# A change to a kernel

A Trainium2 kernel in Tile. Each change is traced through the code before it is run; then its result is given, and at the end why.

## The inputs

From the reference program:

~~~python
kernel_name = 'mk_decoder_postln_d1_seqx_r4_25ef60'
~~~

The reference program's inputs, by name, type and shape:

~~~text
x: float32 [32, 256, 256]
ctx_1024: float32 [32, 256, 256]
L0_attn_W_in: float32 [1024, 256]
L0_attn_b_in: float32 [1024]
L0_attn_conv_w: float32 [512, 1, 3]
L0_attn_conv_b: float32 [512]
L0_attn_W_x: float32 [96, 512]
L0_attn_W_dt: float32 [512, 64]
L0_attn_b_dt: float32 [512]
L0_attn_A_log: float32 [512, 16]
L0_attn_W_out: float32 [256, 512]
L0_attn_b_out: float32 [256]
L0_xattn_w_q: float32 [256, 256]
L0_xattn_b_q: float32 [256]
L0_xattn_w_k: float32 [256, 256]
L0_xattn_b_k: float32 [256]
L0_xattn_w_v: float32 [256, 256]
L0_xattn_b_v: float32 [256]
L0_xattn_w_o: float32 [256, 256]
L0_xattn_b_o: float32 [256]
L0_ffn_w1: float32 [8, 256, 704]
L0_ffn_w3: float32 [8, 256, 704]
L0_ffn_w2: float32 [8, 704, 256]
~~~

## The kernel

This version passes the check below. Lines that stand in the diff are not repeated here, as marked.

~~~python
from contextlib import ExitStack
import concourse.bass as bass
import concourse.tile as tile
from concourse import mybir
from concourse.masks import make_identity
from concourse._compat import with_exitstack
F32 = mybir.dt.float32
AF = mybir.ActivationFunctionType
ALU = mybir.AluOpType
AX = mybir.AxisListType
PSUM = bass.MemoryType.PSUM
DRAM = bass.MemoryType.DRAM
P = 128
B, L, D = 32, 256, 256
DI, NS, DTR = 512, 16, 64
NDC = DI // P
CHUNK = 64
NL = 8
DL = 16
NQ = NS // NL
GB = 2
STRIP = DL * GB
# ... lines 23 to 34 stand in the diff
    nc = tc.nc
    cpool = ctx.enter_context(tc.tile_pool(name="const", bufs=1))
    dram = ctx.enter_context(tc.tile_pool(name="dram", bufs=1, space=DRAM))
    ident = cpool.tile([P, P], F32, name="ident")
    make_identity(nc, ident)
    power = cpool.tile([P, 2, 1], F32, name="power")
    nc.gpsimd.memset(power, -0.5)
    x2d = dram.tile([B, L, D], F32, name="x2d")
    def layernorm(pool, tiles):
        n = len(tiles)
        mv = pool.tile([P, n, 2], F32, tag="ln_mv", name="ln_mv")
        for i, t in enumerate(tiles):
            st = pool.tile([P, 6], F32, tag="ln_st", name="ln_st")
# ... lines 48 to 59 stand in the diff
                t, t, AF.Identity, bias=off[:, i, :], scale=rstd[:, i, :]
            )
    with ExitStack() as ph:
        ph.enter_context(tc.manual_schedule())
        wp = ph.enter_context(tc.tile_pool(name="w", bufs=1))
        keep = ph.enter_context(tc.tile_pool(name="keep", bufs=1))
# ... lines 66 to 78 stand in the diff
            nc.sync.dma_start(xs[b], a["x"][b].rearrange("(t p) d -> p t d", p=P))
        def load_ctx(b):
            cts[b] = unit2.tile([P, 2, L], F32, tag="ctxT", name=f"ctxT_{b}")
            nc.sync.dma_start(cts[b], a["ctxT"][b].rearrange("(k p) t -> p k t", p=P))
        load_x(0)
        def weight(name, rows, cols):
            t = wp.tile([P, rows // P, cols], F32, name=name)
            nc.sync.dma_start(t, a[name].rearrange("(k p) c -> p k c", p=P))
            return t
        def column(name, cols):
            t = wp.tile([P, cols], F32, name=name)
            nc.sync.dma_start(t, a[name])
            return t
        def row(name):
            t = wp.tile([P, D], F32, name=name)
            nc.sync.dma_start(t, a[name].partition_broadcast(P))
            return t
        w_in = weight("w_in", D, 2 * DI)
        b_in = column("b_in", 2 * NDC)
        conv_w = column("conv_w", NDC * 3)
        conv_b = column("conv_b", NDC)
        w_x = weight("w_x", DI, DTR + 2 * NS)
        w_dt = wp.tile([DTR, DI], F32, name="w_dt")
        nc.sync.dma_start(w_dt, a["w_dt"])
        b_dt = column("b_dt", NDC)
        a_neg = wp.tile([P, NJ, GB, NDC * NQ], F32, name="a_neg")
        src = a["a_log"].rearrange("(j r g) (k n) -> j g k r n", r=DL, g=GB, n=NL)
        for k in range(NDC * NQ):
            for j in range(NJ):
                for g in range(GB):
                    nc.sync.dma_start(a_neg[:, j, g, k : k + 1], src[j, g, k].unsqueeze(2))
        nc.scalar.activation(a_neg, a_neg, AF.Exp)
        nc.vector.tensor_scalar_mul(a_neg, a_neg, -1.0)
        b_out = row("b_out")
        w_k = weight("w_k", D, NG * P)
        b_k = column("b_k", NG)
        w_v = weight("w_v", D, D)
        w_out = weight("w_out", DI, D)
        w_q = weight("w_q", D, NG * P)
# ... lines 118 to 124 stand in the diff
        taps = keep.tile([P, NDC * 3, P], F32, name="taps")
        for i in range(NDC * 3):
            nc.vector.tensor_scalar_mul(taps[:, i, :], ident, conv_w[:, i : i + 1])
        das = []
        for i in range(3):
            t = keep.tile([P, GB, NQ, L], F32, name=f"da_{i}")
            nc.gpsimd.memset(t, 0.0)
            das.append(t)
        sel_y = keep.tile([P, GB, STRIP], F32, name="sel_y")
        nc.gpsimd.memset(sel_y, 0.0)
        for g in range(GB):
            at = sel_y[:, g].rearrange("p (r g) -> p g r", g=GB)[:, g]
            nc.gpsimd.memset(at, 1.0)
            for base, sign in ((0, 1), (NL - 1, -1)):
                nc.gpsimd.affine_select(
                    out=at,
                    in_=at,
                    compare_op=ALU.is_ge,
                    fill=0.0,
                    base=base,
                    pattern=[[-sign * NL, DL]],
                    channel_multiplier=sign,
                )
        sel_b = keep.tile([DTR + NS, NQ, P], F32, name="sel_b")
        nc.gpsimd.memset(sel_b, 0.0)
        nc.gpsimd.affine_select(
            out=sel_b.rearrange("k q (r n) -> k q r n", n=NL),
            in_=sel_b.rearrange("k q (r n) -> k q r n", n=NL),
            compare_op=ALU.not_equal,
            fill=1.0,
            base=-DTR,
            pattern=[[-NL, NQ], [0, DL], [-1, NL]],
            channel_multiplier=1,
        )
        v = keep.tile([P, 2, H, 32], F32, name="v")
        nc.gpsimd.memset(v, 0.0)
# ... lines 161 to 166 stand in the diff
        nc.vector.tensor_copy(bv, b_v.to_broadcast([P, 2, P]))
        ps = bank("ps_bv")
        for k in range(2):
            nc.tensor.matmul(ps[:, :D], bv[:, k, :], w_o[:, k, :], start=(k == 0), stop=(k == 1))
        nc.vector.tensor_tensor(b_o, ps[:, :D], b_o, ALU.add)
        def transposes(src):
            ps = bank("ps_tr").rearrange("p (k t n) -> p k t n", k=2, t=2)
            for k in range(2):
                for t in range(2):
                    nc.tensor.transpose(ps[:, k, t, :], src[:, t, k * P : (k + 1) * P], ident)
            return ps.rearrange("p k t n -> p k (t n)")
        def product(name, lefts, rights, halves=2):
            ps = bank(name).rearrange("p (j n) -> p j n", j=2)
            for j in range(halves):
                terms = list(zip(lefts(j), rights(j)))
                for k, (l, r) in enumerate(terms):
                    nc.tensor.matmul(
                        ps[:, j, :], l, r, start=(k == 0), stop=(k == len(terms) - 1)
                    )
# ... lines 186 to 198 stand in the diff
                    "ps_in",
                    lambda j: [
                        w_in[:, k, (2 * m2 + j) * P : (2 * m2 + j + 1) * P] for k in range(2)
# ... lines 202 to 213 stand in the diff
            sress[b] = sres
            for c in range(NDC):
                m = NDC + c
# ... lines 217 to 222 stand in the diff
                    lambda j: [taps[:, 3 * (2 * c2 + j) + k, :] for k in range(3)],
                    lambda j: [xpad[:, 2 * c2 + j, k : k + L] for k in range(3)],
                )
# ... lines 226 to 238 stand in the diff
                nc.tensor.matmul(
                    ps[:R], w_x[:, k, :], u[:, k, :], start=(k == 0), stop=(k == NDC - 1)
                )
# ... lines 242 to 251 stand in the diff
                    lambda j: [w_dt[:, (2 * c2 + j) * P : (2 * c2 + j + 1) * P]],
                    lambda j: [xp[:DTR]],
                )
                for c2 in range(2)
# ... lines 256 to 278 stand in the diff
            nc.sync.dma_start(dds[b][1].rearrange("(c p) t -> p c t", p=P), u)
            load_c(b)
        loads, c_bcs, b_bcs, das_of, bus, hs = {}, {}, {}, {}, {}, {}
        def load_step(i):
            b, k = divmod(i, NBLK)
            t = ldp.tile([P, 2, GB, L], F32, tag="ld", name=f"ld_{b}_{k}")
            for s in range(2):
                src = dds[b][s, k * STRIP : (k + 1) * STRIP].rearrange("(r g) t -> r (g t)", g=GB)
                nc.sync.dma_start(
                    t[:, s].rearrange("p g t -> p (g t)"),
                    src.unsqueeze(1).to_broadcast([DL, NL, GB * L]),
                )
            loads[i] = t
        def load_c(b):
            t = unit2.tile([P, NQ, L], F32, tag="c_bc", name=f"c_bc_{b}")
            for q in range(NQ):
                src = bcds[b][q * NL : (q + 1) * NL]
                nc.sync.dma_start(t[:, q], src.unsqueeze(0).to_broadcast([DL, NL, L]))
            c_bcs[b] = t
        def spread_b(b):
            t = ps_bu.tile([P, NQ, L], F32, tag="b_bc", name=f"b_bc_{b}")
            xp = xps.pop(b)
            for q in range(NQ):
                nc.tensor.matmul(
                    t[:, q, :], sel_b[:, q, :], xp[: DTR + NS], start=True, stop=True
                )
            b_bcs[b] = t
        def decay(i):
            k = i % NBLK
            c, j = k // NJ, k % NJ
            da = das_of[i] = das[i % len(das)]
            for g in range(GB):
                for q in range(NQ):
                    nc.scalar.activation(
                        da[:, g, q].rearrange("p (k t) -> p k t", t=CHUNK)[:, :, 1:],
                        loads[i][:, 0, g].rearrange("p (k t) -> p k t", t=CHUNK)[:, :, 1:],
                        AF.Exp,
                        scale=a_neg[:, j, g, c * NQ + q : c * NQ + q + 1],
                    )
        def inject(i):
            bu = bus[i] = ps_bu.tile([P, GB, NQ, L], F32, tag="bu", name="bu")
            nc.vector.tensor_tensor(
                bu,
                loads.pop(i)[:, 1].unsqueeze(2).to_broadcast([P, GB, NQ, L]),
                b_bcs[i // NBLK].unsqueeze(1).to_broadcast([P, GB, NQ, L]),
                ALU.mult,
            )
        def recur(i):
            h = hs[i] = hp.tile([P, GB, NQ, L], F32, tag="h", name="h")
            nc.vector.tensor_tensor_scan(
                h.rearrange("p g q t -> p (g q t)"),
                das_of.pop(i).rearrange("p g q t -> p (g q t)"),
                bus.pop(i).rearrange("p g q t -> p (g q t)"),
                0.0,
                op0=ALU.mult,
                op1=ALU.add,
            )
        def weigh(i):
            c_bc = c_bcs[i // NBLK].unsqueeze(1).to_broadcast([P, GB, NQ, L])
            nc.gpsimd.tensor_tensor(hs[i], hs[i], c_bc, ALU.mult)
        def reduce(i):
            y = bank("y")[:, :L]
            for g in range(GB):
                for q in range(NQ):
                    for j in range(NJ):
                        nc.tensor.matmul(
                            y[32 * j : 32 * j + 32, :],
                            sel_y[:, g, :],
                            hs[i - NJ + 1 + j][:, g, q, :],
                            start=(g == 0 and q == 0),
                            stop=(g == GB - 1 and q == NQ - 1),
                            tile_position=(0, 32 * j),
                            skip_group_check=True,
                        )
            for j in range(NJ):
                del hs[i - j]
            return y
        def gate(i, y):
            b, c = i // NBLK, i % NBLK // NJ
            if c == 0:
                ygs[b] = unit1.tile([P, NDC, L], F32, tag="yg", name=f"yg_{b}")
            nc.vector.tensor_tensor(ygs[b][:, c, :], y, sress[b][:, c, :], ALU.mult)
# ... lines 361 to 366 stand in the diff
                lambda t: [w_out[:, k, :] for k in range(NDC)],
            )
            def project(w, src, g2):
                return product(
                    "ps_qk",
                    lambda j: [w[:, k, (2 * g2 + j) * P : (2 * g2 + j + 1) * P] for k in range(2)],
                    lambda j: [src[:, k, :] for k in range(2)],
                )
            def biased(dst, bias, pss):
                for g in range(NG):
                    nc.scalar.activation(
                        dst[:, g, :], pss[g // 2][:, g % 2], AF.Identity, bias=bias[:, g : g + 1]
                    )
            pss = [project(w_k, ctxT, g2) for g2 in range(2)]
# ... lines 381 to 411 stand in the diff
                for t in range(2):
                    for j in range(4):
                        r = 32 * j
                        nc.tensor.matmul(
                            ss[j][:, t, :],
                            left[r : r + 32, g, t * P : (t + 1) * P],
                            right[r : r + 32, g, :],
                            start=True,
                            stop=True,
# ... lines 421 to 431 stand in the diff
                for j in range(2):
                    for t in range(2):
                        nc.tensor.transpose(ps[:, j, t, :], mpad[:, t, 2 * g2 + j, :], ident)
                pss.append(ps)
            yield
            for g2, ps in enumerate(pss):
                q2 = qT[:, 2 * g2 : 2 * g2 + 2, :]
# ... lines 439 to 456 stand in the diff
                            stop=(k == 1),
# ... lines 458 to 473 stand in the diff
                nc.vector.reciprocal(rec, o[:, :, :, DK : DK + 1])
                nc.vector.tensor_tensor(
                    att[:, :, g2 * HH : (g2 + 1) * HH, :],
                    o[:, :, :, :DK],
# ... lines 478 to 547 stand in the diff
                load_ctx(b)
                spread_b(b)
            if i + AHEAD < STEPS:
                load_step(i + AHEAD)
            if i + 2 < STEPS:
                decay(i + 2)
# ... lines 554 to 675 stand in the diff
        p = np.zeros((H, 32) + w.shape[1:], w.dtype)
        p[:, :DK] = w.reshape((H, DK) + w.shape[1:])
        return p
    def columns(v):
        v = v.reshape(-1, P, int(np.prod(v.shape[1:], dtype=int)))
        return v.transpose(1, 0, 2).reshape(P, -1)
    b_k = heads(i["L0_xattn_b_k"])
    b_k[:, DK] = 1.0
    return {
        "x": i["x"],
        "ctxT": i["ctx_1024"].transpose(0, 2, 1),
        "w_in": i["L0_attn_W_in"].T,
        "b_in": columns(i["L0_attn_b_in"]),
        "conv_w": columns(i["L0_attn_conv_w"]),
        "conv_b": columns(i["L0_attn_conv_b"]),
        "w_x": i["L0_attn_W_x"].T,
        "w_dt": i["L0_attn_W_dt"].T,
        "b_dt": columns(i["L0_attn_b_dt"]),
        "a_log": columns(i["L0_attn_A_log"]),
        "w_out": i["L0_attn_W_out"].T,
        "b_out": i["L0_attn_b_out"],
        "w_q": heads(i["L0_xattn_w_q"]).reshape(NG * P, D).T,
        "b_q": columns(heads(i["L0_xattn_b_q"]).reshape(-1)),
        "w_k": heads(i["L0_xattn_w_k"]).reshape(NG * P, D).T,
        "b_k": columns(b_k.reshape(-1)),
        "w_v": i["L0_xattn_w_v"].T,
        "b_v": i["L0_xattn_b_v"],
        "w_o": i["L0_xattn_w_o"].T,
        "b_o": i["L0_xattn_b_o"],
        "w1": i["L0_ffn_w1"],
        "w3": i["L0_ffn_w3"],
        "w2": i["L0_ffn_w2"],
    }
def kernel(**inputs):
    import numpy as np
    import concourse.bacc as bacc
    from concourse.bass_utils import run_bass_kernel_spmd
    nc = bacc.Bacc("TRN2", target_bir_lowering=False, num_devices=1)
    arrays, aps = {}, {}
    for name, v in _laid_out({k: np.asarray(v) for k, v in inputs.items()}).items():
        v = np.ascontiguousarray(v)
        arrays[f"in_{name}"] = v
        aps[name] = nc.dram_tensor(
            f"in_{name}", v.shape, mybir.dt.from_np(v.dtype), kind="ExternalInput"
        ).ap()
    out = nc.dram_tensor("out", (B, L, D), F32, kind="ExternalOutput").ap()
    with tile.TileContext(nc) as tc:
        decoder_kernel(tc, aps, out)
    r = run_bass_kernel_spmd(nc, [arrays], core_ids=[0])
    return r.results[0]["out"]
~~~

## The check

Each version is built for the chip and then run in the instruction-level simulator with its race detector on. The run must end, and the outputs must be finite and agree with the reference within bounds. A version can fail by a data race, a semaphore race, a deadlock, NaN or inf, wrong values, a read of memory that it has not written, or a refusal by the build. The simulator fills memory that was never written with NaN and refuses most reads of bytes that still belong to an earlier tile. Tile gives a tile its slot at its first write; tiles of one tag take their slots in the order in which the code first writes them, while other ready work may be reordered; a deadlock over slots is found when the kernel is built. The race detector takes semaphore waits and drains, with what follows from them, as order. Queue order serves between TensorE's matmuls and transposes, except in the row-tile case below; on another engine it does not order a compute instruction's write after an earlier compute instruction's read, whatever the distance. It also counts as data races, when nothing orders them, two engines on one PSUM bank and 32-partition quadrant, reads included; two matmuls from different row tiles of one tiling mode into one bank and quadrant; and two Pool instructions in which different Q7 cores both read or both write the same 16 partitions, the cores being counted from each operand's start partition. A wait on an engine's compute instruction covers its earlier compute instructions. Most reads of SBUF or PSUM bytes last written under another tensor's name are refused, padding included.

## Change 1, to the kernel above

~~~diff
--- before.py
+++ after.py
@@ -23,12 +23,17 @@
 NBLK = DI // STRIP
 NJ = P // STRIP
 STEPS = B * NBLK
-AHEAD = 5
+AHEAD = 4
+HBUFS = 6
+RING = 5
 H, DK = 16, 16
 NG = 4
 E, FF = 8, 704
 NFC = 6
 CT = L // E
+GE = P // CT
+UNITS = B // GE * (E // 2)
+LAG = 6
 EPS = 1e-5
 @with_exitstack
 def decoder_kernel(ctx: ExitStack, tc: tile.TileContext, a: dict, out: bass.AP):
@@ -48,12 +53,14 @@
             nc.vector.bn_stats(st, t)
             nc.vector.bn_aggr(mv[:, i, :], st)
         yield
+        yield
         rstd = pool.tile([P, n, 1], F32, tag="ln_rstd", name="ln_rstd")
         nc.gpsimd.tensor_scalar_add(rstd, mv[:, :, 1:2], EPS)
         nc.gpsimd.tensor_tensor(rstd, rstd, power[:, :n, :], ALU.pow)
         off = pool.tile([P, n, 1], F32, tag="ln_off", name="ln_off")
         nc.gpsimd.tensor_tensor(off, mv[:, :, 0:1], rstd, ALU.mult)
         nc.gpsimd.tensor_scalar_mul(off, off, -1.0)
+        yield
         yield
         for i, t in enumerate(tiles):
             nc.scalar.activation(
@@ -66,13 +73,15 @@
         unit1 = ph.enter_context(tc.tile_pool(name="unit1", bufs=1))
         unit2 = ph.enter_context(tc.tile_pool(name="unit2", bufs=2))
         unit3 = ph.enter_context(tc.tile_pool(name="unit3", bufs=3))
-        esp = ph.enter_context(tc.tile_pool(name="esp", bufs=6))
+        esp = ph.enter_context(tc.tile_pool(name="esp", bufs=4))
+        halves = ph.enter_context(tc.tile_pool(name="halves", bufs=2))
+        fw = ph.enter_context(tc.tile_pool(name="fw", bufs=3))
         ldp = ph.enter_context(tc.tile_pool(name="ldp", bufs=AHEAD + 1))
-        hp = ph.enter_context(tc.tile_pool(name="hp", bufs=7))
+        hp = ph.enter_context(tc.tile_pool(name="hp", bufs=HBUFS))
         small = ph.enter_context(tc.tile_pool(name="small", bufs=4))
         bcd = ph.enter_context(tc.tile_pool(name="bcd", bufs=2, space=DRAM))
         ps_bu = ph.enter_context(tc.tile_pool(name="ps_bu", bufs=1, space=PSUM))
-        ps_mm = ph.enter_context(tc.tile_pool(name="ps_mm", bufs=5, space=PSUM))
+        ps_mm = ph.enter_context(tc.tile_pool(name="ps_mm", bufs=RING, space=PSUM))
         xs, cts = {}, {}
         def load_x(b):
             xs[b] = unit3.tile([P, 2, D], F32, tag="x", name=f"x_{b}")
@@ -118,7 +127,7 @@
         b_q = column("b_q", NG)
         w_o = weight("w_o", D, D)
         b_o = row("b_o")
-        b_v = column_v = wp.tile([P, 2, 1], F32, name="b_v")
+        b_v = wp.tile([P, 2, 1], F32, name="b_v")
         nc.sync.dma_start(b_v, a["b_v"].rearrange("(k p o) -> p k o", p=P, o=1))
         xpad = keep.tile([P, NDC, L + 2], F32, name="xpad")
         nc.gpsimd.memset(xpad[:, :, :2], 0.0)
@@ -161,6 +170,15 @@
         nc.gpsimd.memset(v[:, :, :, DK : DK + 1], 1.0)
         mpad = keep.tile([P, 2, NG, P], F32, name="mpad")
         nc.gpsimd.memset(mpad, 0.0)
+        live = 0
+        def take(n):
+            nonlocal live
+            while live + n > RING:
+                yield
+            live += n
+        def done(n):
+            nonlocal live
+            live -= n
         def bank(name):
             return ps_mm.tile([P, 2 * L], F32, tag="mm", name=name)
         bv = unit1.tile([P, 2, P], F32, tag="xT", name="bv")
@@ -186,13 +204,12 @@
             return ps
         xps, dds, sress, bcds, ygs = {}, {}, {}, {}, {}
         def pre(b):
+            yield from take(1)
             ps = transposes(xs[b])
             yield
             xT = unit1.tile([P, 2, L], F32, tag="xT", name=f"xT_{b}")
             nc.scalar.copy(xT, ps)
-            nc.gpsimd.tensor_tensor(
-                xs[b], xs[b], b_out.unsqueeze(1).to_broadcast([P, 2, D]), ALU.add
-            )
+            done(1)
             yield
             def project(m2):
                 return product(
@@ -202,12 +219,18 @@
                     ],
                     lambda j: [xT[:, k, :] for k in range(2)],
                 )
+            yield from take(2)
             pss = [project(m2) for m2 in range(2)]
             yield
+            nc.gpsimd.tensor_tensor(
+                xs[b], xs[b], b_out.unsqueeze(1).to_broadcast([P, 2, D]), ALU.add
+            )
             for c in range(NDC):
                 nc.scalar.activation(
                     xpad[:, c, 2:], pss[c // 2][:, c % 2], AF.Identity, bias=b_in[:, c : c + 1]
                 )
+            done(2)
+            yield from take(2)
             pss = [project(m2) for m2 in range(2, 4)]
             yield
             sres = unit2.tile([P, NDC, L], F32, tag="sres", name=f"sres_{b}")
@@ -217,6 +240,8 @@
                 nc.scalar.activation(
                     sres[:, c, :], pss[c // 2][:, c % 2], AF.Identity, bias=b_in[:, m : m + 1]
                 )
+            done(2)
+            yield from take(2)
             pss = [
                 product(
                     "ps_conv",
@@ -226,13 +251,16 @@
                 for c2 in range(2)
             ]
             yield
+            expert_step(True)
             nc.scalar.activation(sres, sres, AF.Silu)
             u = unit1.tile([P, NDC, L], F32, tag="u", name=f"u_{b}")
             for c in range(NDC):
                 nc.scalar.activation(
                     u[:, c, :], pss[c // 2][:, c % 2], AF.Silu, bias=conv_b[:, c : c + 1]
                 )
-            yield
+            done(2)
+            yield
+            yield from take(1)
             ps = bank("ps_x")[:, :L]
             R = DTR + 2 * NS
             for k in range(NDC):
@@ -242,10 +270,12 @@
             yield
             xp = unit2.tile([P, L], F32, tag="xp", name=f"xp_{b}")
             nc.scalar.copy(xp[:R], ps[:R])
+            done(1)
             xps[b] = xp
             bcds[b] = bcd.tile([NS, L], F32, tag="bcd", name=f"bcd_{b}")
             nc.sync.dma_start(bcds[b], xp[DTR + NS : R])
             yield
+            yield from take(2)
             pss = [
                 product(
                     "ps_dt",
@@ -256,23 +286,28 @@
             ]
             yield
             z = unit1.tile([P, NDC, L], F32, tag="delta", name=f"delta_{b}")
-            e = unit1.tile([P, NDC, L], F32, tag="e", name=f"ez_{b}")
-            for dst, f in ((e, AF.Abs), (z, AF.Relu)):
-                for c in range(NDC):
+            es = [halves.tile([P, 2, L], F32, tag="e", name=f"ez_{b}") for _ in range(2)]
+            for c in range(NDC):
+                for dst, f in ((es[c // 2][:, c % 2, :], AF.Abs), (z[:, c, :], AF.Relu)):
                     nc.scalar.activation(
-                        dst[:, c, :], pss[c // 2][:, c % 2], f, bias=b_dt[:, c : c + 1]
+                        dst, pss[c // 2][:, c % 2], f, bias=b_dt[:, c : c + 1]
                     )
-            yield
-            nc.scalar.activation(e, e, AF.Exp, scale=-1.0)
-            lw = unit1.tile([P, NDC, L], F32, tag="lw", name=f"lw_{b}")
-            nc.scalar.activation(lw, e, AF.Ln, bias=1.0)
-            yield
-            nc.gpsimd.tensor_tensor(z, z, lw, ALU.add)
-            nc.gpsimd.tensor_scalar(lw, e, 1.0, -1.0, op0=ALU.add, op1=ALU.add)
-            yield
-            nc.gpsimd.tensor_tensor(e, e, lw, ALU.subtract)
-            nc.gpsimd.tensor_tensor(z, z, e, ALU.add)
-            yield
+            done(2)
+            yield
+            for e in es:
+                nc.scalar.activation(e, e, AF.Exp, scale=-1.0)
+            lws = [halves.tile([P, 2, L], F32, tag="lw", name=f"lw_{b}") for _ in range(2)]
+            for e, lw in zip(es, lws):
+                nc.scalar.activation(lw, e, AF.Ln, bias=1.0)
+            yield
+            yield
+            for c2, (e, lw) in enumerate(zip(es, lws)):
+                z2 = z[:, 2 * c2 : 2 * c2 + 2, :]
+                nc.gpsimd.tensor_tensor(z2, z2, lw, ALU.add)
+                nc.gpsimd.tensor_scalar(lw, e, 1.0, -1.0, op0=ALU.add, op1=ALU.add)
+                nc.gpsimd.tensor_tensor(e, e, lw, ALU.subtract)
+                nc.gpsimd.tensor_tensor(z2, z2, e, ALU.add)
+                yield
             dds[b] = bcd.tile([2, DI, L], F32, tag="dd", name=f"dd_{b}")
             nc.sync.dma_start(dds[b][0].rearrange("(c p) t -> p c t", p=P), z)
             nc.gpsimd.tensor_tensor(u, z, u, ALU.mult)
@@ -361,6 +396,7 @@
         def attn(b):
             yg = ygs.pop(b)
             ctxT = cts.pop(b)
+            yield from take(3)
             ps_out = product(
                 "ps_out",
                 lambda t: [yg[:, k, t * P : (t + 1) * P] for k in range(NDC)],
@@ -381,31 +417,44 @@
             yield
             x1 = unit1.tile([P, 2, D], F32, tag="x1", name=f"x1_{b}")
             nc.vector.tensor_tensor(x1, ps_out, xs.pop(b), ALU.add)
+            done(1)
             norm = layernorm(small, [x1[:, t, :] for t in range(2)])
             next(norm)
             kT = unit1.tile([P, NG, L], F32, tag="kT", name=f"kT_{b}")
             biased(kT, b_k, pss)
+            done(2)
             yield
             next(norm)
+            yield
+            next(norm)
+            yield
+            next(norm)
+            yield
+            next(norm, None)
+            yield from take(1)
             ps = product(
                 "ps_v",
                 lambda t: [ctxT[:, k, t * P : (t + 1) * P] for k in range(2)],
                 lambda t: [w_v[:, k, :] for k in range(2)],
             )
             yield
-            next(norm, None)
             nc.scalar.copy(v[:, :, :, :DK], ps.rearrange("p t (h d) -> p t h d", d=DK))
-            yield
+            done(1)
+            yield from take(1)
             ps = transposes(x1)
             yield
             x1T = unit1.tile([P, 2, L], F32, tag="x1T", name=f"x1T_{b}")
             nc.scalar.copy(x1T, ps)
-            nc.gpsimd.tensor_tensor(x1, x1, b_o.unsqueeze(1).to_broadcast([P, 2, D]), ALU.add)
-            yield
+            done(1)
+            yield
+            yield from take(2)
             pss = [project(w_q, x1T, g2) for g2 in range(2)]
             yield
             qT = unit1.tile([P, NG, L], F32, tag="qT", name=f"qT_{b}")
             biased(qT, b_q, pss)
+            done(2)
+            nc.gpsimd.tensor_tensor(x1, x1, b_o.unsqueeze(1).to_broadcast([P, 2, D]), ALU.add)
+            yield
             yield
             def scores(g, left, right):
                 ss = [bank("s").rearrange("p (t n) -> p t n", t=2) for _ in range(4)]
@@ -421,11 +470,14 @@
                         )
                 return ss
             for g in range(NG):
+                yield from take(4)
                 ss = scores(g, qT, kT)
                 yield
                 for j, s in enumerate(ss):
                     nc.vector.tensor_reduce(mpad[:, :, g, 32 * j + DK], s, AX.X, ALU.max)
-            yield
+                done(4)
+                yield
+            yield from take(2)
             pss = []
             for g2 in range(2):
                 ps = bank("ps_m").rearrange("p (j t n) -> p j t n", j=2, t=2)
@@ -439,18 +491,16 @@
                 nc.vector.tensor_tensor(
                     q2, q2, ps.rearrange("p j t n -> p j (t n)"), ALU.subtract
                 )
+            done(2)
             yield
             att = unit1.tile([P, 2, H, DK], F32, tag="att", name=f"att_{b}")
             HH = H // 2
-            oT = None
             def attend(g, ess):
-                nonlocal oT
-                if g % 2 == 0:
-                    oT = bank("ps_oT").rearrange("p (g n) -> p g n", g=2)
+                oT = bank("ps_oT")[:, :L]
                 for k in range(2):
                     for j in range(4):
                         nc.tensor.matmul(
-                            oT[32 * j : 32 * j + 32, g % 2, :],
+                            oT[32 * j : 32 * j + 32, :],
                             v[:, k, 4 * g + j, :],
                             ess[j][:, k, :],
                             start=(k == 0),
@@ -458,16 +508,16 @@
                             tile_position=(0, 32 * j),
                             skip_group_check=True,
                         )
-            def divide(g2, oT):
-                oS = unit1.tile([P, 2, L], F32, tag="oS", name="oS")
-                nc.scalar.copy(oS, oT)
-                yield
+                return oT
+            def divide(g2, oS):
+                yield from take(1)
                 ps = bank("ps_oB").rearrange("p (t j n) -> p t j n", t=2, j=2)
                 for t in range(2):
                     for j in range(2):
                         nc.tensor.transpose(
                             ps[:, t, j, :], oS[:, j, t * P : (t + 1) * P], ident
                         )
+                yield
                 yield
                 o = ps.rearrange("p t g (j c) -> p t (g j) c", c=32)
                 rec = small.tile([P, 2, HH, 1], F32, tag="rec", name="rec")
@@ -478,70 +528,212 @@
                     rec.to_broadcast([P, 2, HH, DK]),
                     ALU.mult,
                 )
-            last, div = None, iter(())
+                done(1)
+            last, oS = None, None
             for g in range(NG + 1):
+                yield from take((4 if g < NG else 0) + (1 if g else 0))
                 if g < NG:
                     ss = scores(g, kT, qT)
-                yield
-                next(div, None)
+                if g:
+                    oT = attend(g - 1, last)
+                yield
                 ess = []
                 if g < NG:
                     for s in ss:
                         es = esp.tile([P, 2, L], F32, tag="es", name="es")
                         nc.scalar.activation(es, s, AF.Exp, scale=1.0 / DK**0.5)
                         ess.append(es)
+                    done(4)
                 if last is not None:
-                    attend(g - 1, last)
-                    if g == 2:
-                        div = divide(0, oT)
+                    if g % 2:
+                        oS = unit1.tile([P, 2, L], F32, tag="x1T", name="oS")
+                    nc.scalar.copy(oS[:, (g - 1) % 2, :], oT)
+                    done(1)
                 last = ess
                 yield
-                next(div, None)
-            for _ in div:
-                pass
-            for _ in divide(1, oT):
-                yield
-            yield
+                if g and g % 2 == 0:
+                    yield from divide(g // 2 - 1, oS)
+                    yield
+            yield
+            yield from take(1)
             ps = transposes(att.rearrange("p t h d -> p t (h d)"))
             yield
-            aT = unit1.tile([P, 2, L], F32, tag="aT", name=f"aT_{b}")
+            aT = unit1.tile([P, 2, L], F32, tag="x1T", name=f"aT_{b}")
             nc.scalar.copy(aT, ps)
-            yield
+            done(1)
+            yield
+            yield from take(1)
             ps = product(
                 "ps_o",
                 lambda t: [aT[:, k, t * P : (t + 1) * P] for k in range(2)],
                 lambda t: [w_o[:, k, :] for k in range(2)],
             )
             yield
-            x2 = unit1.tile([P, 2, D], F32, tag="x2", name=f"x2_{b}")
-            nc.vector.tensor_tensor(x2, ps, x1, ALU.add)
-            for _ in layernorm(small, [x2[:, t, :] for t in range(2)]):
-                yield
-            yield
-            nc.sync.dma_start(x2d[b].rearrange("(t p) d -> p t d", p=P), x2)
+            yield
+            nc.vector.tensor_tensor(x1, ps, x1, ALU.add)
+            done(1)
+            for _ in layernorm(small, [x1[:, t, :] for t in range(2)]):
+                yield
+            yield
+            nc.sync.dma_start(x2d[b].rearrange("(t p) d -> p t d", p=P), x1)
+        FS = [(e, f) for e in range(2) for f in range(NFC - 1)] + [(e, NFC - 1) for e in range(2)]
+        FULL = len(FS) - 2
+        REST = FF - (NFC - 1) * P
+        w13s, w2s, xes = {}, {}, {}
+        def load_w13(u, which, e):
+            t = fw.tile([P, 2, FF], F32, tag="w13", name=f"{which}_{u}_{e}")
+            src = a[which][2 * (u % 4) + e].rearrange("(k p) f -> p k f", p=P)
+            nc.sync.dma_start(t, src)
+            w13s[u, which, e] = t
+        def load_w2(u, e):
+            t = unit1.tile([P, NFC, D], F32, tag="w2", name=f"w2_{u}_{e}")
+            src = a["w2"][2 * (u % 4) + e]
+            full = (NFC - 1) * P
+            nc.sync.dma_start(t[:, : NFC - 1, :], src[:full].rearrange("(k p) d -> p k d", p=P))
+            nc.sync.dma_start(t[:REST, NFC - 1, :], src[full:])
+            w2s[u, e] = t
+        def rows_of(t, u, e):
+            g, ee = u // 4, 2 * (u % 4) + e
+            return t[GE * g : GE * (g + 1), CT * ee : CT * (ee + 1), :]
+        def load_xe(u):
+            xes[u] = unit1.tile([P, 2, D], F32, tag="xe", name=f"xe_{u}")
+            for e in range(2):
+                nc.sync.dma_start(xes[u][:, e, :], rows_of(x2d, u, e))
+        def expert_loads(u):
+            load_xe(u)
+            load_w2(u, 0)
+        HOLD = object()
+        def expert_unit(u):
+            xe = xes.pop(u)
+            yield from take(1)
+            ps = bank("ps_xe").rearrange("p (k e n) -> p k e n", k=2, e=2)
+            for k in range(2):
+                for e in range(2):
+                    nc.tensor.transpose(ps[:, k, e, :], xe[:, e, k * P : (k + 1) * P], ident)
+            yield
+            x2T = unit1.tile([P, 2, 2, P], F32, tag="x2T", name=f"x2T_{u}")
+            nc.scalar.copy(x2T, ps)
+            done(1)
+            yield
+            def hidden(which, b):
+                ps = bank("ps_h").rearrange("p (i n) -> p i n", i=4)
+                for i in range(4):
+                    e, f = FS[4 * b + i]
+                    m = min(P, FF - f * P)
+                    for k in range(2):
+                        nc.tensor.matmul(
+                            ps[:m, i, :],
+                            w13s[u, which, e][:, k, f * P : f * P + m],
+                            x2T[:, k, e, :],
+                            start=(k == 0),
+                            stop=(k == 1),
+                        )
+                return ps
+            def parts(b):
+                if 4 * b + 4 <= FULL:
+                    return [(P, 0, 4)]
+                return [(P, 0, 2), (REST, 2, 4)]
+            h = unit1.tile([P, len(FS), P], F32, tag="h_ff", name=f"h_{u}")
+            for b in range(3):
+                yield from take(1)
+                ps = hidden("w1", b)
+                yield
+                for m, i, j in parts(b):
+                    nc.scalar.copy(h[:m, 4 * b + i : 4 * b + j, :], ps[:m, i:j, :])
+                done(1)
+                yield
+            load_w13(u, "w3", 1)
+            yield HOLD
+            nc.scalar.activation(h[:, :FULL, :], h[:, :FULL, :], AF.Silu)
+            nc.scalar.activation(h[:REST, FULL:, :], h[:REST, FULL:, :], AF.Silu)
+            yield
+            for b in range(3):
+                yield from take(1)
+                ps = hidden("w3", b)
+                yield
+                yield
+                for m, i, j in parts(b):
+                    at_ = h[:m, 4 * b + i : 4 * b + j, :]
+                    nc.vector.tensor_tensor(at_, at_, ps[:m, i:j, :], ALU.mult)
+                done(1)
+                if b == 1 and u + 1 < UNITS:
+                    load_w13(u + 1, "w1", 0)
+            yield from take(1)
+            po = bank("ps_down").rearrange("p (e n) -> p e n", e=2)
+            for e in range(2):
+                terms = [i for i in range(len(FS)) if FS[i][0] == e]
+                for i in terms:
+                    f = FS[i][1]
+                    m = min(P, FF - f * P)
+                    nc.tensor.matmul(
+                        po[:, e, :],
+                        h[:m, i, :],
+                        w2s[u, e][:m, f, :],
+                        start=(i == terms[0]),
+                        stop=(i == terms[-1]),
+                    )
+                yield
+                if e == 0:
+                    load_w2(u, 1)
+                    if u + 1 < UNITS:
+                        load_w13(u + 1, "w1", 1)
+                    yield
+            nc.vector.tensor_tensor(xe, po, xe, ALU.add)
+            done(1)
+            for _ in layernorm(small, [xe[:, e, :] for e in range(2)]):
+                yield
+            yield
+            for e in range(2):
+                nc.sync.dma_start(rows_of(out, u, e), xe[:, e, :])
+            if u + 1 < UNITS:
+                load_w13(u + 1, "w3", 0)
+                if (u + 1) % 4:
+                    expert_loads(u + 1)
+        unit, held = iter(()), False
+        def expert_step(on_hold=False):
+            nonlocal held
+            if held == on_hold:
+                held = next(unit, None) is HOLD
         def run(gen, n=1):
             for _ in range(n):
                 if next(gen, gen) is gen:
                     return
-        later = {}
-        def at(i, f):
-            later.setdefault(i, []).append(f)
+        def drain(gen):
+            tries = 0
+            for _ in gen:
+                tries += 1
+                assert tries < 1000, (live, i, [getattr(c, 'gi_frame', None) and c.gi_frame.f_lineno for c in (nxt, prev, sums, unit)])
+                for o in (nxt, prev, sums):
+                    if o is not gen:
+                        run(o)
+                if unit is not gen:
+                    expert_step()
         def summed(i):
+            yield
+            yield from take(1)
             y = reduce(i)
-            at(i + 3, lambda: gate(i, y))
+            yield
+            gate(i, y)
+            done(1)
         for _ in pre(0):
             pass
         for i in range(AHEAD):
             load_step(i)
         for i in range(2):
             decay(i)
-        nxt, prev = iter(()), iter(())
-        for i in range(STEPS + 4):
+        nxt, prev, sums = iter(()), iter(()), iter(())
+        for i in range(STEPS + 6):
             b, k = divmod(i, NBLK)
+            if k == 0:
+                drain(nxt)
+                nxt = iter(())
             if k == 0 and b < B:
-                for _ in nxt:
-                    pass
-                nxt = iter(())
+                u = b - LAG
+                if u >= 0:
+                    if u % 4 == 0:
+                        expert_loads(u)
+                    drain(unit)
+                    unit = expert_unit(u)
                 if b + 1 < B:
                     load_x(b + 1)
                     nxt = pre(b + 1)
@@ -554,122 +746,39 @@
             if i < STEPS:
                 inject(i)
             run(prev)
+            expert_step()
             if i < STEPS:
+                if len(hs) == HBUFS:
+                    drain(sums)
                 recur(i)
             run(nxt)
             run(prev)
             if i < STEPS:
                 weigh(i)
-            for f in later.pop(i, ()):
-                f()
+            run(sums)
             if i % NJ == NJ - 1 and i < STEPS:
-                at(i + 2, lambda i=i: summed(i))
-            run(prev if k % 2 else nxt)
-            if k == 3 and b:
-                for _ in prev:
-                    pass
+                drain(sums)
+                sums = summed(i)
+            if b == LAG - 1 and k == NBLK - 1:
+                for which, e in (("w1", 0), ("w1", 1), ("w3", 0)):
+                    load_w13(0, which, e)
+            expert_step()
+            run(prev)
+            if k % 2 == 0:
+                run(nxt)
+            if b + 1 == B and k == NBLK // 2:
+                expert_step(True)
+            if k == 5 and b:
+                drain(prev)
                 prev = attn(b - 1)
-        for _ in prev:
-            pass
-    with ExitStack() as ph:
-        f1 = ph.enter_context(tc.tile_pool(name="f1", bufs=2))
-        fh = ph.enter_context(tc.tile_pool(name="fh", bufs=2))
-        fe = ph.enter_context(tc.tile_pool(name="fe", bufs=4))
-        small = ph.enter_context(tc.tile_pool(name="fsmall", bufs=4))
-        ps_g = ph.enter_context(tc.tile_pool(name="ps_g", bufs=2, space=PSUM))
-        ps_o = ph.enter_context(tc.tile_pool(name="ps_o", bufs=2, space=PSUM))
-        ps_t = ph.enter_context(tc.tile_pool(name="ps_t", bufs=2, space=PSUM))
-        G = B // 4
-        TH = 512
-        loaded = {}
-        def load(e):
-            w1 = f1.tile([P, 2, FF], F32, tag="w1", name=f"w1_{e}")
-            nc.sync.dma_start(w1, a["w1"][e].rearrange("(k p) f -> p k f", p=P))
-            w3 = f1.tile([P, 2, FF], F32, tag="w3", name=f"w3_{e}")
-            nc.sync.dma_start(w3, a["w3"][e].rearrange("(k p) f -> p k f", p=P))
-            w2 = f1.tile([P, NFC, D], F32, tag="w2", name=f"w2_{e}")
-            full = (NFC - 1) * P
-            nc.sync.dma_start(
-                w2[:, : NFC - 1, :], a["w2"][e, :full].rearrange("(k p) d -> p k d", p=P)
-            )
-            nc.sync.dma_start(w2[: FF - full, NFC - 1, :], a["w2"][e, full:])
-            xe = f1.tile([P, G, D], F32, tag="xe", name=f"xe_{e}")
-            src = x2d.rearrange("(g j) t d -> j t g d", j=4)
-            for j in range(4):
-                nc.sync.dma_start(
-                    xe[CT * j : CT * (j + 1)], src[j, CT * e : CT * (e + 1)]
-                )
-            loaded[e] = (w1, w3, w2, xe)
-        def up(e, half, x2T):
-            w1, w3, w2, xe = loaded[e]
-            h = fh.tile([P, NFC, TH], F32, tag="h", name="h_ff")
-            cols = slice(half * TH, (half + 1) * TH)
-            for f in range(NFC):
-                m = min(P, FF - f * P)
-                pg = ps_g.tile([P, TH], F32, tag="pg", name="pg")
-                pu = ps_g.tile([P, TH], F32, tag="pu", name="pu")
-                for w, ps in ((w1, pg), (w3, pu)):
-                    for k in range(2):
-                        nc.tensor.matmul(
-                            ps[:m],
-                            w[:, k, f * P : f * P + m],
-                            x2T[:, k, cols],
-                            start=(k == 0),
-                            stop=(k == 1),
-                        )
-                sg = fe.tile([P, TH], F32, tag="sg", name="sg")
-                nc.scalar.activation(sg[:m], pg[:m], AF.Silu)
-                nc.vector.tensor_tensor(h[:m, f, :], sg[:m], pu[:m], ALU.mult)
-            return h
-        def down(e, half, h):
-            w1, w3, w2, xe = loaded[e]
-            for g2 in range(2):
-                ps = ps_o.tile([P, 2, D], F32, tag="po", name="po")
-                for j in range(2):
-                    t = 2 * g2 + j
-                    for f in range(NFC):
-                        m = min(P, FF - f * P)
-                        nc.tensor.matmul(
-                            ps[:, j, :],
-                            h[:m, f, t * P : (t + 1) * P],
-                            w2[:m, f, :],
-                            start=(f == 0),
-                            stop=(f == NFC - 1),
-                        )
-                g = 4 * half + 2 * g2
-                xo = fe.tile([P, 2, D], F32, tag="xo", name="xo")
-                nc.vector.tensor_tensor(xo, ps, xe[:, g : g + 2, :], ALU.add)
-                for _ in layernorm(small, [xo[:, j, :] for j in range(2)]):
-                    pass
-                dst = out.rearrange("(g j) t d -> j t g d", j=4)
-                for j in range(4):
-                    nc.sync.dma_start(
-                        dst[j, CT * e : CT * (e + 1), g : g + 2, :], xo[CT * j : CT * (j + 1)]
-                    )
-        load(0)
-        pending = None
-        for e in range(E):
-            xe = loaded[e][3]
-            x2T = f1.tile([P, 2, G * P], F32, tag="x2T", name=f"x2T_{e}")
-            for g2 in range(G // 2):
-                ps = ps_t.tile([P, 2, 2, P], F32, tag="pt", name="pt")
-                for k in range(2):
-                    for j in range(2):
-                        nc.tensor.transpose(
-                            ps[:, k, j, :], xe[:, 2 * g2 + j, k * P : (k + 1) * P], ident
-                        )
-                nc.scalar.copy(
-                    x2T[:, :, 2 * g2 * P : (2 * g2 + 2) * P],
-                    ps.rearrange("p k j n -> p k (j n)"),
-                )
-            for half in range(2):
-                h = up(e, half, x2T)
-                if pending is not None:
-                    down(*pending)
-                pending = (e, half, h)
-                if half == 0 and e + 1 < E:
-                    load(e + 1)
-        down(*pending)
+        drain(unit)
+        for u in range(B - LAG, UNITS):
+            if u == UNITS - 4:
+                drain(prev)
+            if u % 4 == 0:
+                expert_loads(u)
+            unit = expert_unit(u)
+            drain(unit)
 def _laid_out(i):
     import numpy as np
     def heads(w):
~~~

### Trace

**Step 1. Hunks in order.**
- Constants: AHEAD 4, HBUFS 6, RING 5, GE = 128/32 = 4, UNITS = 32/4·4 = 32, LAG 6.
- `layernorm`: two more yields (four in all).
- Pools: esp 4, new `halves` (2) and `fw` (3), hp 6, ps_mm RING.
- `take`/`done`: a trace-time count of live `mm` banks.
- `pre`: takes, `expert_step(True)` before Silu, `e`/`lw` split into halves.
- `attn`: takes, single-half `oT`, `oS` and `aT` on tag `x1T`, x2 kept in x1.
- New expert units: tags `w13` (fw), and `w2`, `xe`, `x2T`, `h_ff` (unit1, one slot each).
- Driver: `drain`, `summed`, `expert_step`, expert loads at block starts; the second phase is removed.

**Step 2. PSUM.** `bu` is 2·2·256·4 = 4 KiB, two banks; `b_bc` one; RING five: eight banks, which fits. `ps_h` holds 4·128 fp32 = 2 KiB. Its groups run one after another, each with its own `start`, so clearing bits harms no finished sum. No generator holds a bank while it waits in `take`: in `attn`, g = 1..3 takes 5 after `done(4)`, for g = 2 and 3 also after `done(1)`. No hold-and-wait arises in the count.

**Step 3. h ring.** `summed(3)` is created at i=3, yields at i=4 and reduces at i=5. Before `recur(6)` the list holds 4 and 5. If it was blocked, `len(hs) == HBUFS` forces `drain(sums)`. Closed.

**Step 4. x2d.** Unit 4g reads batches 4g..4g+3. `attn(4g+3)` begins at b=4g+4, k=5 and is drained at b=4g+5, k=5, and `expert_loads(4g)` comes at b=4g+6. The tail drains `prev` at u=28; i=517 (b=32, k=5) has created `attn(31)`. Written before read.

**Step 5. Expert shapes.** FS has 12 entries, FULL = 10, REST = 64. The last block reads only `[:REST]` rows, of `h` and of `w2` alike. `w13`: the fourth load reuses w1_0's slot after `hidden("w1", 2)`, so three slots suffice. `x1T` reuse: x1T is last read by the q projection, and each `oS` by `divide` before the next allocation.

**Step 6. `expert_loads` placement.** At k=0:
`if u % 4 == 0: expert_loads(u)` and only then `drain(unit)`.
Tags `xe` and `w2` have one slot. Is unit u−1 always finished here? Inside it, `load_w2(u, 1)` comes after the e=0 down products, and `xe` is read to the end. This needs the trip count.

**Step 7. Steps of each generator.**
- Unit: u1 transposes, u2 copy, u3–u8 three w1 blocks, u9 `yield HOLD`. After HOLD, `expert_step()` does nothing; only `expert_step(True)` in `pre` resumes it (or a drain, or k=8 of the last batch).
- `pre`: r1 transposes, r2 copy, r3, r4, r5 two-bank products, r6 the `expert_step(True)`.
- `attn`: s1..s48; s22 takes 4 (g=0), s24, s26 and s31 take 5.
- Per trip: prev, expert, nxt, prev, sums, expert, prev, and nxt again on even k.

**Step 8. Steady state of `attn`.** From k=6, three runs a trip give s1..s23 by k=13. s24 needs five banks and waits for y until the third slot of k=14; s27 ends k=15. From b=2 this repeats, since the drain at k=5 finishes s46–s48.

**Step 9. Batch 6, unit 0, held False (live in brackets).**
- k0: s28 (1), u1 (2), r1 (3), s29, u2 (2), s30 (1), r2 (0).
- k1: s31 takes 5; u3 and r3 blocked; s32 (0), y (1), u3 (2), s33 (3).
- k2: s34 (2), u4 (1), r3 (3), s35 (4), gate (3), u5 (4), s36, r4 (4).
- k3: s37 (3), u6 (2), r5 (2), s38, u7 (3), s39 (4).
- k4: s40 (3), u8 (2), then r6: `held` is False, so `if held == on_hold` does nothing. Later in k4, u9 returns HOLD.

The resume point is missed by one call. No other `expert_step(True)` comes in batch 6.

**Step 10. Does the missed hold correct itself?** At b=7, k=0, `drain(unit)` finishes unit 0 by plain iteration and never clears `held`. Unit 1 therefore starts with `held` True, and its first step is taken by r6 of the next `pre`, near k=3. It reaches HOLD around k=7 and stays there until b=8. Units 2 and 3 repeat this: one r6 per batch gives only u1. So at b=10, k=0, unit 3 stands at HOLD, with its w3 blocks and down products not yet issued.

**Step 11. Consequence at b=10.** `expert_loads(4)` issues `xe_4`, then `w2_4_0`, ahead of unit 3's remaining code. `xe_4` needs the slot of `xe_3`, which is read until unit 3 ends. Unit 3's e=1 products need `w2_3_1`, which comes after `w2_4_0` in the one-slot `w2` tag, and after `xe_4` on the same sync queue. `w2_4_0` is released only after unit 4 reads it, and unit 4 needs `xe_4`. The circle is: xe_4 → end of unit 3 → w2_3_1 → release of w2_4_0 → unit 4 → xe_4. Reordering other ready work does not open it, since first writes within a tag keep code order.

**Step 12. Remaining: `yg`.** The drain at k=5 can run `gate` for c=0 of batch b before `attn(b-1)` reads the older `yg` in the single slot. The ps_out matmuls depend on no such gate, and four other banks exist, so PE can still get ahead of the waiting VectorE write. No cycle follows from the printed lines. The shape `[4,32,256]` into `[128,256]` resembles `load_step`'s DMA of `[16,8,512]` into `[128,512]`, the same row order.

**Step 13. Weighing.** PSUM, DRAM order and the h ring hold. The certain fault is the one-slot `xe`/`w2` circle at u=4, fixed by trace order and independent of timing. The build is expected to find a slot deadlock; residual doubt lies in the hand count of yields.

Verdict before the run: it deadlocks (chance of passing: 12 in 100).

### Result

The version deadlocked.

~~~text
DeadlockException: Deadlock detected!
Tile xe_4_7278 (needed by I-7279, InstDMACopy from kernel.py::601) is waiting for a slot of tag 'xe' of pool 'unit1' (bufs=1); all of that tag's slots are held by xe_3_6613.
If the tiles on a line above must be live at the same time, raise bufs= for their tag or give some of them another tag.
  line 831, in kernel: with tile.TileContext(nc) as tc:
~~~

## Trying a fix

Step 11 found this circle: xe_4 needs the only slot of tag 'xe' (bufs=1), held by xe_3. Step 6 names the faulty order: `expert_loads(u)` before `drain(unit)`. A repair must trace unit 3's end first; the tail loop already drains before loading.

~~~diff
--- before.py
+++ after.py
@@ -731,7 +731,7 @@
                 u = b - LAG
                 if u >= 0:
+                    drain(unit)
                     if u % 4 == 0:
                         expert_loads(u)
-                    drain(unit)
                     unit = expert_unit(u)
                 if b + 1 < B:
~~~

With the drain first, unit 3's last reads of `xe_3` and the whole use of `w2_3_1` precede `xe_4` and `w2_4_0`, on the sync queue and within both tags. Slot counts, SBUF totals and yields stay unchanged. The missed hold only shifts pacing. Risks are a later fault hidden so far: the early `gate` write of `yg` in step 12, or the untested tail. The pattern up to batch 10 raised neither, so passing is likely. Chance of passing: 80 in 100.

The patched version passed the check.

The build now ends and the outputs agree, in the simulator and not on a chip, so the order of the two calls was the fault. The patch cures it.

The forecast's "The pattern up to batch 10 raised neither" is no evidence about the tail, which is traced after that point; only the passing run covers it. The uncleared `held` remains and affects pacing.

## Why change 1 failed

The deciding rule is in the stated check: tiles of one tag are first written in the order of the code. In a one-slot tag, a load issued before the older tile's last use must not be something that this last use waits for.

Before the change, the second phase was straight-line code with `bufs=2` in `f1`. There `down(*pending)`, which finished the previous expert, came before `load(e + 1)`, so a slot was always on its way to release.

On a chip. The build stops while the instructions are being ordered, so no program exists and nothing reaches a chip.

The trace in hindsight. The trace's verdict was right, by the right cause. Step 6 asked the question, and steps 9 and 10 showed unit 3 unfinished.

The positions in step 10 hold for unit 1, although batch 6 had r6 at k=4. At b=7, k=0, `drain(unit)` also runs `prev` at each yield of unit 0 and carries `attn` past s31, so r3 is not blocked at k=1 and r6 falls at k=3. Eight more calls from the second slot of k=3 put HOLD at k=7.

Step 8's yield count fits the hunks, which print every line of `attn` that the kernel listing leaves out. Its last sentence is false from b=7 to b=30: there `attn` already ends at k=4, so the drain at k=5 has nothing to finish, and s1 finds too few free banks until the second slot of k=6. s27 still ends k=15, so steps 9 and 10 stand. Step 12's early `gate` also stands in the patched version, which passed, so that doubt is settled for this check.

To carry over. When resumable generators share one-slot tags, check at each point that issues the next unit's loads whether the previous generator has been run to its end. Count its yields, and any hold that only one call can release, to find where it stands.
